# Moving the bias-row, LayerNorm-row and position-table loads of the token phase from the scalar queue to the sync queue, and doing the projection-bias matmul ahead of the rounds

A Trainium2 kernel in raw Bass, reviewed for correctness before it was run.

## The reference

~~~python
import numpy as np
import jax
import jax.numpy as jnp
def _softmax(x, axis=-1):
    return jax.nn.softmax(x, axis=axis)
def _gelu(x):
    return jax.nn.gelu(x, approximate=True)
def _silu(x):
    return jax.nn.silu(x)
def _sigmoid(x):
    return jax.nn.sigmoid(x)
def _layernorm(x, axis=-1, eps=1e-05):
    m = jnp.mean(x, axis=axis, keepdims=True)
    v = jnp.var(x, axis=axis, keepdims=True)
    return (x - m) / jnp.sqrt(v + eps)
def _scatter_add(tgt, idx, src, axis=0):
    return tgt.at[idx].add(src)
def _segment_sum(src, seg, n):
    return jax.ops.segment_sum(src, seg, n)
kernel_name = 'mk_vit_tower_postln_d1_tok_img1024_r4_1adfb1'
def setup_inputs(seed: int=0):
    np.random.seed(seed)
    _w = jnp.asarray
    def _rec_inputs():
        import jax
        import jax.numpy as jnp
        _rk = jax.random.key(seed)
        x = -0.00016672 + 0.999947 * jax.random.normal(jax.random.fold_in(_rk, 1), (64, 3, 96, 96), jnp.float32)
        return x
    x = _rec_inputs()
    def _L0_tok_setup():
        import jax, jax.numpy as jnp
        import numpy as np
        B, C, H, W = (64, 3, 96, 96)
        P = 16
        NP = H // P * (W // P)
        PD = C * P * P
        ED = 256
        NCLS = 1
        def _layernorm(x, g, b, eps=1e-05):
            mu = jnp.mean(x, axis=-1, keepdims=True)
            var = jnp.mean(jnp.square(x - mu), axis=-1, keepdims=True)
            return (x - mu) * jax.lax.rsqrt(var + eps) * g + b
        key = jax.random.key(seed)
        ks = jax.random.split(key, 8)
        x = jax.random.normal(ks[0], (B, C, H, W), dtype=jnp.float32)
        ln1_g = jnp.ones((PD,), jnp.float32)
        ln1_b = jnp.zeros((PD,), jnp.float32)
        W_proj = jax.random.normal(ks[1], (PD, ED), jnp.float32) / np.sqrt(PD)
        b_proj = jnp.zeros((ED,), jnp.float32)
        ln2_g = jnp.ones((ED,), jnp.float32)
        ln2_b = jnp.zeros((ED,), jnp.float32)
        cls_token = jax.random.normal(ks[2], (1, NCLS, ED), jnp.float32)
        pos_emb = jax.random.normal(ks[3], (1, NP + NCLS, ED), jnp.float32)
        return {'x': x, 'ln1_g': ln1_g, 'ln1_b': ln1_b, 'W_proj': W_proj, 'b_proj': b_proj, 'ln2_g': ln2_g, 'ln2_b': ln2_b, 'cls_token': cls_token, 'pos_emb': pos_emb}
    _L0_tok_all = _L0_tok_setup()
    _L0_tok_in = {k: v for k, v in _L0_tok_all.items() if k in ('ln1_g', 'ln1_b', 'W_proj', 'b_proj', 'ln2_g', 'ln2_b', 'cls_token', 'pos_emb')}
    del _L0_tok_all
    def _L0_attn_setup():
        import jax, jax.numpy as jnp
        import numpy as np
        HIDDEN = 256
        HEADS = 16
        HEAD_DIM = HIDDEN // HEADS
        SCALE = HEAD_DIM ** (-0.5)
        key = jax.random.key(seed)
        ks = jax.random.split(key, 9)
        init = 1.0 / np.sqrt(HIDDEN)
        hidden_states = jax.random.normal(ks[0], (8, 256, HIDDEN), dtype=jnp.float32)
        def lin(k):
            kw, kb = jax.random.split(k)
            W = jax.random.uniform(kw, (HIDDEN, HIDDEN), jnp.float32, -init, init)
            b = jax.random.uniform(kb, (HIDDEN,), jnp.float32, -init, init)
            return (W, b)
        Wq, bq = lin(ks[1])
        Wk, bk = lin(ks[2])
        Wv, bv = lin(ks[3])
        Wo, bo = lin(ks[4])
        return {'hidden_states': hidden_states, 'Wq': Wq, 'bq': bq, 'Wk': Wk, 'bk': bk, 'Wv': Wv, 'bv': bv, 'Wo': Wo, 'bo': bo}
    _L0_attn_all = _L0_attn_setup()
    _L0_attn_in = {k: v for k, v in _L0_attn_all.items() if k in ('Wq', 'bq', 'Wk', 'bk', 'Wv', 'bv', 'Wo', 'bo')}
    del _L0_attn_all
    def _L0_ffn_setup():
        import jax, jax.numpy as jnp
        import numpy as np
        NUM_HEADS = 16
        TOP_K = 2
        key = jax.random.key(seed)
        ks = jax.random.split(key, 5)
        B, S, D, E = (4, 512, 256, 8)
        scale = 0.02
        return {'x': jax.random.normal(ks[0], (B, S, D), dtype=jnp.float32), 'W_qkv': jax.random.normal(ks[1], (D, 3 * D), dtype=jnp.float32) * scale, 'b_qkv': jnp.zeros((3 * D,), dtype=jnp.float32), 'W_gate': jax.random.normal(ks[2], (D, E), dtype=jnp.float32) * scale, 'b_gate': jnp.zeros((E,), dtype=jnp.float32), 'W_experts': jax.random.normal(ks[3], (E, D, D), dtype=jnp.float32) * scale, 'b_experts': jnp.zeros((E, D), dtype=jnp.float32)}
    _L0_ffn_all = _L0_ffn_setup()
    _L0_ffn_in = {k: v for k, v in _L0_ffn_all.items() if k in ('W_qkv', 'b_qkv', 'W_gate', 'b_gate', 'W_experts', 'b_experts')}
    del _L0_ffn_all
    return {'x': x, 'L0_tok_ln1_g': _L0_tok_in['ln1_g'], 'L0_tok_ln1_b': _L0_tok_in['ln1_b'], 'L0_tok_W_proj': _L0_tok_in['W_proj'], 'L0_tok_b_proj': _L0_tok_in['b_proj'], 'L0_tok_ln2_g': _L0_tok_in['ln2_g'], 'L0_tok_ln2_b': _L0_tok_in['ln2_b'], 'L0_tok_cls_token': _L0_tok_in['cls_token'], 'L0_tok_pos_emb': _L0_tok_in['pos_emb'], 'L0_attn_Wq': _L0_attn_in['Wq'], 'L0_attn_bq': _L0_attn_in['bq'], 'L0_attn_Wk': _L0_attn_in['Wk'], 'L0_attn_bk': _L0_attn_in['bk'], 'L0_attn_Wv': _L0_attn_in['Wv'], 'L0_attn_bv': _L0_attn_in['bv'], 'L0_attn_Wo': _L0_attn_in['Wo'], 'L0_attn_bo': _L0_attn_in['bo'], 'L0_ffn_W_qkv': _L0_ffn_in['W_qkv'], 'L0_ffn_b_qkv': _L0_ffn_in['b_qkv'], 'L0_ffn_W_gate': _L0_ffn_in['W_gate'], 'L0_ffn_b_gate': _L0_ffn_in['b_gate'], 'L0_ffn_W_experts': _L0_ffn_in['W_experts'], 'L0_ffn_b_experts': _L0_ffn_in['b_experts']}
def reference(x, L0_tok_ln1_g, L0_tok_ln1_b, L0_tok_W_proj, L0_tok_b_proj, L0_tok_ln2_g, L0_tok_ln2_b, L0_tok_cls_token, L0_tok_pos_emb, L0_attn_Wq, L0_attn_bq, L0_attn_Wk, L0_attn_bk, L0_attn_Wv, L0_attn_bv, L0_attn_Wo, L0_attn_bo, L0_ffn_W_qkv, L0_ffn_b_qkv, L0_ffn_W_gate, L0_ffn_b_gate, L0_ffn_W_experts, L0_ffn_b_experts):
    import jax
    import jax.numpy as jnp
    def _L0_tok_ref(x, ln1_g, ln1_b, W_proj, b_proj, ln2_g, ln2_b, cls_token, pos_emb):
        import jax, jax.numpy as jnp
        import numpy as np
        B, C, H, W = (64, 3, 96, 96)
        P = 16
        NP = H // P * (W // P)
        PD = C * P * P
        ED = 256
        NCLS = 1
        def _layernorm(x, g, b, eps=1e-05):
            mu = jnp.mean(x, axis=-1, keepdims=True)
            var = jnp.mean(jnp.square(x - mu), axis=-1, keepdims=True)
            return (x - mu) * jax.lax.rsqrt(var + eps) * g + b
        b = x.shape[0]
        h, w = (H // P, W // P)
        patches = x.reshape(b, C, h, P, w, P)
        patches = patches.transpose(0, 2, 4, 3, 5, 1).reshape(b, h * w, P * P * C)
        z = _layernorm(patches, ln1_g, ln1_b)
        z = jnp.einsum('bnp,pe->bne', z, W_proj) + b_proj
        z = _layernorm(z, ln2_g, ln2_b)
        cls = jnp.broadcast_to(cls_token, (b, NCLS, ED))
        z = jnp.concatenate([cls, z], axis=1)
        z = z + pos_emb
        return z
    def _L0_attn_ref(hidden_states, Wq, bq, Wk, bk, Wv, bv, Wo, bo):
        import jax, jax.numpy as jnp
        import numpy as np
        HIDDEN = 256
        HEADS = 16
        HEAD_DIM = HIDDEN // HEADS
        SCALE = HEAD_DIM ** (-0.5)
        b, s, d = hidden_states.shape
        q = (hidden_states @ Wq.T + bq).reshape(b, s, HEADS, HEAD_DIM)
        k = (hidden_states @ Wk.T + bk).reshape(b, s, HEADS, HEAD_DIM)
        v = (hidden_states @ Wv.T + bv).reshape(b, s, HEADS, HEAD_DIM)
        q = q * SCALE
        scores = jnp.einsum('bqhd,bkhd->bhqk', q, k)
        probs = jax.nn.softmax(scores.astype(jnp.float32), axis=-1).astype(scores.dtype)
        out = jnp.einsum('bhqk,bkhd->bqhd', probs, v).reshape(b, s, d)
        return out @ Wo.T + bo
    def _L0_ffn_ref(x, W_qkv, b_qkv, W_gate, b_gate, W_experts, b_experts):
        import jax, jax.numpy as jnp
        import numpy as np
        NUM_HEADS = 16
        TOP_K = 2
        B, S, D = x.shape
        H = NUM_HEADS
        hd = D // H
        E = W_gate.shape[-1]
        qkv = (x @ W_qkv + b_qkv).reshape(B, S, 3, H, hd)
        q, k, v = (qkv[:, :, 0], qkv[:, :, 1], qkv[:, :, 2])
        attn = jnp.einsum('bqhd,bkhd->bhqk', q, k) / jnp.sqrt(jnp.asarray(hd, x.dtype))
        attn = jax.nn.softmax(attn, axis=-1)
        attn_out = jnp.einsum('bhqk,bkhd->bqhd', attn, v).reshape(B, S, D)
        gate = jax.nn.softmax(x @ W_gate + b_gate, axis=-1)
        top_g, top_i = jax.lax.top_k(gate, TOP_K)
        combine = jnp.sum(jax.nn.one_hot(top_i, E, dtype=x.dtype) * top_g[..., None], axis=2)
        expert_out = jnp.einsum('bsd,edf->bsef', x, W_experts) + b_experts
        moe_out = jnp.einsum('bsef,bse->bsf', expert_out, combine)
        return attn_out + moe_out
    h = _L0_tok_ref(x, L0_tok_ln1_g, L0_tok_ln1_b, L0_tok_W_proj, L0_tok_b_proj, L0_tok_ln2_g, L0_tok_ln2_b, L0_tok_cls_token, L0_tok_pos_emb)
    h = _layernorm(h + _L0_attn_ref(h, L0_attn_Wq, L0_attn_bq, L0_attn_Wk, L0_attn_bk, L0_attn_Wv, L0_attn_bv, L0_attn_Wo, L0_attn_bo), axis=-1)
    h = _layernorm(h + _L0_ffn_ref(h, L0_ffn_W_qkv, L0_ffn_b_qkv, L0_ffn_W_gate, L0_ffn_b_gate, L0_ffn_W_experts, L0_ffn_b_experts), axis=-1)
    return h
_drawn_inputs = setup_inputs
def setup_inputs(seed=0):
    import zlib
    import numpy as np
    out = dict(_drawn_inputs(seed))
    spreads = {'L0_tok_ln1_g': (1.0, 0.2),
     'L0_tok_ln1_b': (0.0, 0.1),
     'L0_tok_b_proj': (0.0, 0.1),
     'L0_tok_ln2_g': (1.0, 0.2),
     'L0_tok_ln2_b': (0.0, 0.1),
     'L0_ffn_b_qkv': (0.0, 0.1),
     'L0_ffn_b_gate': (0.0, 0.1),
     'L0_ffn_b_experts': (0.0, 0.332)}
    factors = {'L0_attn_bq': 23.068, 'L0_attn_bk': 64.0, 'L0_attn_bv': 3.222}
    for name, (base, spread) in spreads.items():
        noise = np.random.default_rng([zlib.crc32(name.encode()), seed]).standard_normal(out[name].shape)
        drawn = base * np.exp(spread * noise) if base else spread * noise
        out[name] = jnp.asarray(drawn.astype(out[name].dtype))
    for name, factor in factors.items():
        out[name] = (out[name] * factor).astype(out[name].dtype)
    return out
~~~

## The kernel before

This version passed the check below.

Parts that the change does not touch are left out, as marked.

~~~python
from contextlib import ExitStack, contextmanager
import concourse.bass as bass
from concourse import mybir
F32 = mybir.dt.float32
F32R = mybir.dt.float32r
U32 = mybir.dt.uint32
ALU = mybir.AluOpType
ACT = mybir.ActivationFunctionType
AX = mybir.AxisListType
P = 128
B, CH, IMG = 64, 3, 96
PATCH = 16
GRID = IMG // PATCH
D = 256
DC = D // P
HEADS, HD = 16, 16
E = 8
EPS = 1e-5
NPOS = GRID * GRID + 1
NPT = GRID * GRID // 2
NT = NPT + 1
NTOK = NPOS * B
HP = GRID // 2
ROWPIX = PATCH * IMG
FC = CH * PATCH * PATCH // P
IG = 8
GC = IG * NPOS
HC = HEADS // DC
UNITS = B // 2 * DC
KEYROWS = 3 * NPOS
VW = HD + 1
QPAD = 64
# ... lines 33 to 66 left out
def rows_of(i, l, per=GRID):
    return B if isinstance(i, int) and i * per + l == NT - 1 else P
def patch_tokens(nc, a, keep):
    h, hT_hi, hT_lo, ps = keep["h"], keep["hT_hi"], keep["hT_lo"], keep["ps"]
    wqkv_hi, wqkv_lo, wo_hi, wo_lo = keep["wqkv_hi"], keep["wqkv_lo"], keep["wo_hi"], keep["wo_lo"]
    ident, bias_col = keep["ident"], keep["bias_col"]
    with phase(nc) as (ctx, taken):
        def sb(name, shape, dt=F32):
            return ctx.enter_context(nc.sbuf_tensor(name, shape, dt))
        def sem(name):
            taken.append(nc.alloc_semaphore(name))
            return taken[-1]
        xs = sb("xs", [P, HP, CH, ROWPIX])
        xn = sb("xn", [P, 2, CH * PATCH * PATCH])
        xT = sb("xT", [P, 2, FC * P])
        zs = sb("zs", [P, 2, D])
        t1 = sb("t1", [P, 2, D])
        hn = sb("hn", [P, 2, D])
        hraw = sb("hraw", [P, 2, D])
        hcls = sb("hcls", [B, 2, D])
        hcls_sum = sb("hcls_sum", [B, D])
        w_raw = sb("w_raw", [P, 4, DC, D])
        wp = sb("wp", [P, 2, CH, D])
        wpg = sb("wpg", [P, 2, CH, D])
        rows12 = sb("rows12", [12, P])
        rows4 = sb("rows4", [4, FC * P // 2])
        gcol = sb("gcol", [P, CH, 4])
        bmat = sb("bmat", [P, FC, P])
        bp_row = sb("bp_row", [P, D])
        zbias = sb("zbias", [P, D])
        g2_row = sb("g2_row", [P, D])
        b2_row = sb("b2_row", [P, D])
        bo_row = sb("bo_row", [P, D])
        stat = sb("stat", [P, 2, CH * 6])
        mv = sb("mv", [P, 2, 2])
        ve = sb("ve", [P, 2])
        sd = sb("sd", [P, 2])
        rstd = sb("rstd", [P, 2])
        nmu = sb("nmu", [P, 2])
        stat2 = sb("stat2", [P, 2, 6])
        mv2 = sb("mv2", [P, 2, 2])
        ve2 = sb("ve2", [P, 2])
        sd2 = sb("sd2", [P, 2])
        rstd2 = sb("rstd2", [P, 2])
        in_x = [sem(f"in_x{r}") for r in range(HP)]
        in_pos = [sem(f"in_pos{r}") for r in range(HP)]
        in_cls, in_rows, in_b, in_w, in_wp = map(sem, ("in_cls", "in_rows", "in_b", "in_w", "in_wp"))
        ident_zero, ident_made, cols_ps, cols_sb = map(sem, ("ident_zero", "ident_made", "cols_ps", "cols_sb"))
        wT_ps, wT_hi, wT_lo, bmat_made, zb_ps, zb_made, gain_made = map(
            sem, ("wT_ps", "wT_hi", "wT_lo", "bmat_made", "zb_ps", "zb_made", "gain_made"))
        table_made, cls_made, cls_ps, cls_raw, cls_hi, cls_out = map(
            sem, ("table_made", "cls_made", "cls_ps", "cls_raw", "cls_hi", "cls_out"))
        carried, carried_pool = sem("carried"), sem("carried_pool")
        statd, aggr, vard, sdev, rsd, nmud, xnd, xT_ps, xTd = map(
            sem, ("statd", "aggr", "vard", "sdev", "rsd", "nmud", "xnd", "xT_ps", "xTd"))
        z_ps, zsd, stat2d, aggr2, var2, sdev2, rsd2, t1d, hnd, h_ps, hrawd, hhi, hlo, hres = map(
            sem, ("z_ps", "zsd", "stat2d", "aggr2", "var2", "sdev2", "rsd2", "t1d", "hnd", "h_ps", "hrawd",
                  "hhi", "hlo", "hres"))
        def xT_bank(r):
            return ps[:, 1024 * r:1024 * r + FC * P]
        def z_bank(r):
            return ps[:, 2048 + 512 * r:2048 + 512 * r + D]
        def h_bank(r):
            return ps[:, 3072 + 512 * r:3072 + 512 * r + D]
        def w_bank(n):
            return ps[:, 3072 + 512 * (n % 2):3072 + 512 * (n % 2) + D]
        def turned(n):
            j, ic = n // DC, n % DC
            if j == 3:
                return wo_hi[:, ic, :], wo_lo[:, ic, :]
            return wqkv_hi[:, ic, j * D:(j + 1) * D], wqkv_lo[:, ic, j * D:(j + 1) * D]
        def weights_of(l):
            return {1: range(0, 3), 2: range(3, 6), 3: range(6, 8)}.get(l, ())
        block = ctx.enter_context(nc.Block())
        @block.sync
        def _(sp):
            for hp in range(HP):
                for c in range(CH):
                    for h2 in range(2):
                        r0 = PATCH * (2 * hp + h2)
                        sp.dma_start(xs[B * h2:B * h2 + B, hp, c, :],
                                     a["x"][:, c, r0:r0 + PATCH, :].rearrange("b r q -> b (r q)")).then_inc(in_x[hp], 16)
                if hp == 0:
                    for j, name in enumerate(("wq", "wk", "wv", "wo")):
                        sp.dma_start(w_raw[:, j, :, :], a[name].rearrange("(c p) n -> p c n", p=P)).then_inc(in_w, 16)
        @block.gpsimd
        def _(pool):
            pool.memset(ident[:, :], 0.0).then_inc(ident_zero, 1)
            pool.wait_ge(ident_zero, 1)
            pool.affine_select(out=ident[:, :], in_=ident[:, :], compare_op=ALU.not_equal, fill=1.0,
                               base=0, pattern=[[-1, P]], channel_multiplier=1).then_inc(ident_made, 1)
            pool.wait_ge(cols_sb, 2)
            pool.wait_ge(in_wp, 16)
            for half in range(2):
                for c in range(CH):
                    pool.tensor_scalar(wpg[:, half, c, :], wp[:, half, c, :], gcol[:, c, half:half + 1], 1.0,
                                       ALU.mult, ALU.mult).then_inc(gain_made, 1)
            def step(i, l):
                if l < HP and live(i, GRID, 2 * l, NPT):
                    for hp in (range(i, i + 1) if isinstance(i, int) else range(1, HP)):
                        pool.wait_ge(in_pos[hp], 32)
                    part = h[:, ds((i * GRID + 2 * l) * D, 2 * D)].rearrange("p (w d) -> p w d", d=D)
                    pool.tensor_tensor(part, part, b2_row[:, :].unsqueeze(1).to_broadcast([P, 2, D]),
                                       ALU.add).then_inc(table_made, 1)
                if isinstance(i, int) and i == 0 and l == 4:
                    pool.wait_ge(in_rows, 64)
                    pool.wait_ge(cls_made, 1)
                    pool.tensor_tensor(h[0:B, NPT * D:NT * D], hcls_sum[:, :], bo_row[0:B, :], ALU.add).then_inc(cls_out, 1)
                    pool.wait_ge(cls_raw, 1)
                    pool.wait_ge(cls_hi, 1)
                    pool.tensor_tensor(tile_cols(hT_lo, HP, 0), by_tile(hraw[:, 0, 0:DC * B]),
                                       tile_cols(hT_hi, HP, 0).bitcast(F32), ALU.subtract).then_inc(cls_out, 1)
                if live(i, GRID, l - 4, NPT):
                    r, n = (l - 4) % 2, i * GRID + (l - 4)
                    wait(pool, hnd, n + 1)
                    alone(pool, carried_pool)
                    pool.tensor_tensor(h[:, ds(n * D, D)], hn[:, r, :], bo_row[:, :], ALU.add).then_inc(hres, 1)
                if live(i, GRID, l - 5, NPT):
                    r, n = (l - 5) % 2, i * GRID + (l - 5)
                    wait(pool, hrawd, n + 1)
                    wait(pool, hhi, n + 1)
                    pool.tensor_tensor(tile_cols(hT_lo, i, l - 5), by_tile(hraw[:, r, :]),
                                       tile_cols(hT_hi, i, l - 5).bitcast(F32), ALU.subtract).then_inc(hlo, 1)
            rounds(pool, HP, GRID, 5, step)
        @block.scalar
        def _(act):
            act.dma_start(rows12[0:2, :], a["bq"].rearrange("(c p) -> c p", p=P)).then_inc(in_b, 16)
            act.dma_start(rows12[2:4, :], a["bk"].rearrange("(c p) -> c p", p=P)).then_inc(in_b, 16)
            act.dma_start(rows12[4:6, :], a["bv"].rearrange("(c p) -> c p", p=P)).then_inc(in_b, 16)
            act.dma_start(rows12[6:12, :], a["b_qkv"].rearrange("(c p) -> c p", p=P)).then_inc(in_b, 16)
            act.dma_start(rows4[0:2, :], a["ln1_g"].rearrange("(h f) -> h f", h=2)).then_inc(in_b, 16)
            act.dma_start(rows4[2:4, :], a["ln1_b"].rearrange("(h f) -> h f", h=2)).then_inc(in_b, 16)
            act.dma_start(wp[:, :, :, :],
                          a["w_proj"].rearrange("(h p c) n -> p h (c n)", h=2, c=CH).rearrange(
                              "p h (c n) -> p h c n", c=CH)).then_inc(in_wp, 16)
            for row, name in ((bp_row, "b_proj"), (g2_row, "ln2_g"), (b2_row, "ln2_b"), (bo_row, "bo")):
                act.dma_start(row[:, :], a[name].partition_broadcast(P)).then_inc(in_rows, 16)
            act.dma_start(hcls[:, 0, :], a["pos"][0, 0, :].partition_broadcast(B)).then_inc(in_cls, 16)
            act.dma_start(hcls[:, 1, :], a["cls"][0, 0, :].partition_broadcast(B)).then_inc(in_cls, 16)
            for hp in range(HP):
                for h2 in range(2):
                    s = 1 + 2 * GRID * hp + GRID * h2
                    act.dma_start(h[B * h2:B * h2 + B, hp * GRID * D:(hp + 1) * GRID * D],
                                  a["pos"][0, s:s + GRID, :].rearrange("s d -> (s d)").partition_broadcast(B)
                                  ).then_inc(in_pos[hp], 16)
            def step(i, l):
                if live(i, GRID, l - 1, NPT):
                    r, n = (l - 1) % 2, i * GRID + (l - 1)
                    hp, w = i + (l - 1) // GRID, (l - 1) % GRID
                    wait(act, nmud, n + 1)
                    wait(act, xT_ps, n - 1)
                    src = xs[:, ds(hp, 1), :, :].rearrange("p o c (y w q) -> p (o c) y w q", w=GRID, q=PATCH)
                    act.activation(xn[:, r, :].rearrange("p (c y q) -> p c y q", c=CH, q=PATCH), src[:, :, :, w, :],
                                   ACT.Identity, bias=nmu[:, r:r + 1], scale=rstd[:, r:r + 1]).then_inc(xnd, 1)
                if live(i, GRID, l - 2, NPT):
                    r, n = (l - 2) % 2, i * GRID + (l - 2)
                    wait(act, xT_ps, n + 1)
                    wait(act, z_ps, n - 1)
                    act.activation(xT[:, r, :], xT_bank(r), ACT.Copy).then_inc(xTd, 1)
                if live(i, GRID, l - 5, NPT):
                    r, n = (l - 5) % 2, i * GRID + (l - 5)
                    wait(act, h_ps, n + 1)
                    wait(act, hlo, n)
                    wait(act, cls_out, 2)
                    act.activation(hraw[:, r, :], h_bank(r), ACT.Copy).then_inc(hrawd, 1)
                    act.activation(tile_cols(hT_hi, i, l - 5), by_tile(h_bank(r)), ACT.Copy).then_inc(hhi, 1)
                if live(i, GRID, l - 3, NPT):
                    r, n = (l - 3) % 2, i * GRID + (l - 3)
                    wait(act, var2, n + 1)
                    wait(act, rsd2, n - 1)
                    act.activation(sd2[:, r:r + 1], ve2[:, r:r + 1], ACT.Sqrt).then_inc(sdev2, 1)
                if isinstance(i, int) and i == 0:
                    for n in weights_of(l):
                        act.wait_ge(wT_ps, n + 1)
                        act.activation(turned(n)[0], w_bank(n), ACT.Copy).then_inc(wT_hi, 1)
                    if l == 3:
                        act.wait_ge(cls_ps, 1)
                        act.activation(hraw[:, 0, 0:DC * B], h_bank(0)[:, 0:DC * B], ACT.Copy).then_inc(cls_raw, 1)
                        act.activation(tile_cols(hT_hi, HP, 0), by_tile(h_bank(0)[:, 0:DC * B]), ACT.Copy).then_inc(cls_hi, 1)
                if live(i, GRID, l, NPT):
                    r, n = l % 2, i * GRID + l
                    wait(act, vard, n + 1)
                    wait(act, rsd, n - 1)
                    act.activation(sd[:, r:r + 1], ve[:, r:r + 1], ACT.Sqrt).then_inc(sdev, 1)
            rounds(act, HP, GRID, 5, step)
        @block.tensor
        def _(pe):
            pe.wait_ge(ident_made, 1)
            pe.wait_ge(in_b, 96)
            pe.transpose(ps[:, 3584:3596], rows12[:, :], ident[0:12, 0:12])
            for c in range(CH):
                last = pe.transpose(ps[:, 3600 + 4 * c:3604 + 4 * c], rows4[:, c:FC * P // 2:CH], ident[0:4, 0:4])
            last.then_inc(cols_ps, 1)
            def step(i, l):
                if live(i, GRID, l - 2, NPT):
                    r, n = (l - 2) % 2, i * GRID + (l - 2)
                    wait(pe, xTd, n + 1)
                    wait(pe, zsd, n - 1)
                    if isinstance(i, int) and i == 0:
                        pe.wait_ge(gain_made, FC)
                        if l == 3:
                            pe.wait_ge(zb_made, 1)
                    for f in range(FC):
                        last = pe.matmul(z_bank(r), xT[:, r, f * P:(f + 1) * P], wpg[:, f % 2, f // 2, :],
                                         start=(f == 0), stop=(f == FC - 1))
                    last.then_inc(z_ps, 1)
                if live(i, GRID, l - 1, NPT):
                    r, n = (l - 1) % 2, i * GRID + (l - 1)
                    wait(pe, xnd, n + 1)
                    wait(pe, xTd, n - 1)
                    for f in range(FC):
                        last = pe.transpose(xT_bank(r)[:, f * P:(f + 1) * P], xn[:, r, f * P:(f + 1) * P], ident[:, :])
                    last.then_inc(xT_ps, 1)
                if isinstance(i, int) and i == 0:
                    if l == 1:
                        pe.wait_ge(bmat_made, FC)
                        pe.wait_ge(in_wp, 16)
                        for f in range(FC):
                            last = pe.matmul(z_bank(1), bmat[:, f, :], wp[:, f // CH, f % CH, :], start=(f == 0),
                                             stop=(f == FC - 1))
                        last.then_inc(zb_ps, 1)
                    for n in weights_of(l):
                        j, ic = n // DC, n % DC
                        pe.wait_ge(in_w, 64)
                        if n == 1:
                            pe.wait_ge(cols_sb, 2)
                        wait(pe, wT_hi, n - 1)
                        wait(pe, wT_lo, n - 1)
                        for oc in range(DC):
                            last = pe.transpose(w_bank(n)[:, P * oc:P * (oc + 1)], w_raw[:, j, oc, ic * P:(ic + 1) * P],
                                                ident[:, :])
                        last.then_inc(wT_ps, 1)
                    if l == 3:
                        pe.wait_ge(cls_made, 1)
                        pe.wait_ge(wT_lo, 7)
                        pe.wait_ge(wT_hi, 7)
                        for c in range(DC):
                            last = pe.transpose(h_bank(0)[:, c * B:(c + 1) * B], hcls_sum[:, c * P:(c + 1) * P],
                                                ident[0:B, 0:B])
                        last.then_inc(cls_ps, 1)
                if live(i, GRID, l - 4, NPT):
                    r, n = (l - 4) % 2, i * GRID + (l - 4)
                    wait(pe, hnd, n + 1)
                    wait(pe, hhi, n - 1)
                    wait(pe, cls_hi, 1)
                    wait(pe, wT_lo, 8)
                    for c in range(DC):
                        last = pe.transpose(h_bank(r)[:, c * P:(c + 1) * P], hn[:, r, c * P:(c + 1) * P], ident[:, :])
                    last.then_inc(h_ps, 1)
            rounds(pe, HP, GRID, 5, step)
        @block.vector
        def _(dve):
            dve.wait_ge(cols_ps, 1)
            dve.tensor_copy(bias_col[:, :], ps[:, 3584:3596]).then_inc(cols_sb, 1)
            dve.tensor_copy(gcol[:, :, :], ps[:, 3600:3612].rearrange("p (c f) -> p c f", f=4)).then_inc(cols_sb, 1)
            dve.wait_ge(cols_sb, 2)
            for f in range(FC):
                dve.tensor_copy(bmat[:, f, :], gcol[:, f % CH, 2 + f // CH:3 + f // CH].to_broadcast([P, P])
                                ).then_inc(bmat_made, 1)
            def step(i, l):
                now, nrm, z, fin = (live(i, GRID, l - lag, NPT) for lag in (0, 1, 3, 4))
                n, r = i * GRID + l, l % 2
                n1, r1 = i * GRID + (l - 1), (l - 1) % 2
                n3, r3 = i * GRID + (l - 3), (l - 3) % 2
                n4, r4 = i * GRID + (l - 4), (l - 4) % 2
                if nrm:
                    wait(dve, sdev, n1 + 1)
                    wait(dve, xnd, n1 - 1)
                    dve.reciprocal(rstd[:, r1:r1 + 1], sd[:, r1:r1 + 1]).then_inc(rsd, 1)
                if fin:
                    wait(dve, sdev2, n4 + 1)
                    wait(dve, hnd, n4 - 1)
                    dve.reciprocal(rstd2[:, r4:r4 + 1], sd2[:, r4:r4 + 1]).then_inc(rsd2, 1)
                if nrm:
                    wait(dve, rsd, n1 + 1)
                    dve.tensor_scalar(nmu[:, r1:r1 + 1], mv[:, r1, 0:1], rstd[:, r1:r1 + 1], -1.0, ALU.mult,
                                      ALU.mult).then_inc(nmud, 1)
                if fin:
                    wait(dve, hnd, n4 - 1)
                    dve.scalar_tensor_tensor(out=t1[:, r4, :], in0=zs[:, r4, :], scalar=mv2[:, r4, 0:1],
                                             in1=g2_row[:, :], op0=ALU.subtract, op1=ALU.mult).then_inc(t1d, 1)
                if z:
                    wait(dve, z_ps, n3 + 1)
                    wait(dve, t1d, n3 - 1)
                    dve.tensor_tensor(zs[:, r3, :], z_bank(r3), zbias[:, :], ALU.add).then_inc(zsd, 1)
                if fin:
                    wait(dve, t1d, n4 + 1)
                    wait(dve, rsd2, n4 + 1)
                    if l % 2 == 0:
                        wait(dve, table_made, i * HP + (l - 4) // 2 + 1)
                    wait(dve, h_ps, n4 - 1)
                    wait(dve, hres, n4 - 1)
                    dve.scalar_tensor_tensor(out=hn[:, r4, :], in0=t1[:, r4, :], scalar=rstd2[:, r4:r4 + 1],
                                             in1=h[:, ds(n4 * D, D)], op0=ALU.mult, op1=ALU.add).then_inc(hnd, 1)
                if z:
                    wait(dve, zsd, n3 + 1)
                    wait(dve, aggr2, n3 - 1)
# ... lines 364 to 369 left out
                if now:
                    if isinstance(i, int):
                        dve.wait_ge(in_x[i], 16 * 2 * CH)
                    elif l == 0:
                        for hp in range(1, HP):
                            dve.wait_ge(in_x[hp], 16 * 2 * CH)
                    wait(dve, aggr, n - 1)
                    alone(dve, carried)
                    src = xs[:, ds(i, 1), :, :].rearrange("p o c (y w q) -> p (o c) y w q", w=GRID, q=PATCH)
                    for c in range(CH):
                        dve.bn_stats(stat[:, r, 6 * c:6 * c + 6], src[:, c, :, l, :]).then_inc(statd, 1)
                if z:
# ... lines 382 to 384 left out
                if now:
                    wait(dve, statd, CH * n + CH)
                    wait(dve, nmud, n - 1)
                    alone(dve, carried)
# ... lines 389 to 392 left out
                if isinstance(i, int) and i == 0:
# ... lines 394 to 396 left out
                    if l == 2:
                        dve.wait_ge(zb_ps, 1)
                        dve.wait_ge(in_rows, 64)
                        dve.tensor_tensor(zbias[:, :], z_bank(1), bp_row[:, :], ALU.add).then_inc(zb_made, 1)
                        dve.wait_ge(zb_made, 1)
                    for n in weights_of(l):
                        hi, lo = turned(n)
                        dve.wait_ge(wT_hi, n + 1)
                        dve.tensor_tensor(lo, w_bank(n), hi.bitcast(F32), ALU.subtract).then_inc(wT_lo, 1)
            rounds(dve, HP, GRID, 5, step)
def attention(nc, a, keep, first):
    hT_hi, hT_lo, ps = keep["hT_hi"], keep["hT_lo"], keep["ps"]
# ... lines 409 to 411 left out
    PER = 2 * IG
    AHEAD = IG
    ROUNDS = UNITS // PER
    TAIL = AHEAD + 10
    FREE = 4
    CHUNKS = (2, 3, 0, 1, 4, 5)
    with phase(nc) as (ctx, taken):
        def sb(name, shape, dt=F32):
            return ctx.enter_context(nc.sbuf_tensor(name + tag, shape, dt))
        def sem(name):
            taken.append(nc.alloc_semaphore(name + tag))
# ... lines 423 to 430 left out
        PW = HC * NPOS + NPOS
# ... lines 432 to 508 left out
        @block.sync
        def _(sp):
            if first:
                for e in range(E):
                    if e >= 2:
                        sp.wait_ge(exp_lo, e - 1)
                    sp.dma_start(raw[:, e % 2, :].rearrange("p (c n) -> p c n", c=DC),
                                 a["w_exp"][e].rearrange("(c p) n -> p c n", p=P)).then_inc(in_exp[e % 2], 16)
            else:
                sp.wait_ge(y_zero, 1)
                rows = y[:, :].rearrange("r (p d) -> r p d", d=D)
                left = a["left"].rearrange("(p m) s d -> m s p d", m=2)
                for im in range(2):
                    for s0, s1 in ((0, 1), (1, NPOS)):
                        sp.dma_start(rows[QPAD * im + s0:QPAD * im + s1, :, :], left[im, s0:s1, :, :]).then_inc(in_y, 16)
        @block.scalar
        def _(act):
# ... lines 526 to 569 left out
        def _(pe):
            def step(i, l):
                if live(i, PER, l - AHEAD, UNITS):
# ... lines 573 to 581 left out
                    for im in range(2):
                        b = ((l % IG) // 2) * 2 + im
                        q0 = c * GC + b * NPOS
                        last = pe.matmul(s_bank(r)[QPAD * im:QPAD * im + QPAD, :], qT[:, st, q0:q0 + QPAD],
                                         kbd[:, st, c, :, b * NPOS:(b + 1) * NPOS], start=True, stop=True)
                    last.then_inc(s_ps, 1)
                if l % IG < 6 and live(i, 2, l // IG, IG):
                    g, m, j = 2 * i + l // IG, l % IG, CHUNKS[l % IG]
                    wait(pe, qkv_sb, 6 * g + m - (isinstance(i, int) and g == 0))
                    terms = [(w, x, c) for w, x in ((wqkv_hi, hT_hi), (wqkv_lo, hT_hi), (wqkv_hi, hT_lo)) for c in range(DC)]
                    for m, (w, x, c) in enumerate(terms):
                        rhs = x[:, c * NTOK:(c + 1) * NTOK].rearrange("p (s b) -> p s b", b=B)[:, :, ds(IG * g, IG)]
                        last = pe.matmul(qkv_bank(i, l), w[:, c, j * P:(j + 1) * P], rhs,
                                         start=(m == 0), stop=(m == len(terms) - 1))
                    last.then_inc(qkv_ps, 1)
                if l % 2 == 0 and live(i, PER // 2, (l - AHEAD) // 2, B // 2):
                    p, st = i * (PER // 2) + (l - AHEAD) // 2, ((l - AHEAD) // IG) % 2
# ... lines 599 to 601 left out
                    for im in range(2):
                        b = ((l % IG) // 2) * 2 + im
                        for c in range(DC):
                            v0 = (c * IG + b) * KEYROWS
                            last = pe.transpose(v_bank[:, im * D + c * P:im * D + (c + 1) * P],
                                                vT[:, st, v0:v0 + KEYROWS], ident[:, :])
                    last.then_inc(v_ps, 1)
                if live(i, PER, l - AHEAD - 2, UNITS):
                    n, r = i * PER + (l - AHEAD - 2), (l - 2) % 2
                    wait(pe, exp_made, n + 1)
                    wait(pe, pT_sb, n - 1)
                    for t in range(3):
                        last = pe.transpose(pT_bank(r)[:, t * P:(t + 1) * P],
                                            prob[:, (l - 2) % 4, t * KEYROWS:(t + 1) * KEYROWS], ident[:, :])
                    last.then_inc(pT_ps, 1)
                if live(i, PER, l - AHEAD - 3, UNITS):
                    n, r, c = i * PER + (l - AHEAD - 3), (l - 3) % 2, (l - 3) % 2
# ... lines 619 to 623 left out
                    for t in range(3):
                        heads = min(3, HC - 3 * t)
                        h0 = HC * c + 3 * t
                        for im in range(2):
                            v0 = (HEADS * im + h0) * VW
                            last = pe.matmul(o_bank[QPAD * im:QPAD * im + QPAD, h0 * VW:(h0 + heads) * VW],
                                             pT[:, r, t * P + QPAD * im:t * P + QPAD * im + QPAD],
                                             vbd[:, pr, v0:v0 + heads * VW], start=True, stop=True)
                    last.then_inc(o_ps, 1)
                if first and l % 2 == 1 and live(i, PER // 2, (l - AHEAD - 5) // 2, B // 2):
                    p, r = i * (PER // 2) + (l - AHEAD - 5) // 2, ((l - AHEAD - 5) // 2) % 2
                    wait(pe, o_made, p + 1)
                    wait(pe, oT_sb, 2 * p)
                    for c in range(DC):
                        last = pe.transpose(oT_bank[:, c * P:(c + 1) * P], osb[:, r, c * P:(c + 1) * P], ident[:, :])
                    last.then_inc(oT_ps, 1)
            rounds(pe, ROUNDS, PER, TAIL, step)
        @block.vector
# ... lines 642 to 732 left out
RSQRT = 14
def norm_and_experts(nc, a, keep):
# ... lines 735 to 737 left out
    with phase(nc) as (ctx, taken):
        def sb(name, shape, dt=F32):
            return ctx.enter_context(nc.sbuf_tensor(name, shape, dt))
        def sem(name):
            taken.append(nc.alloc_semaphore(name))
# ... lines 743 to 790 left out
        DIRECT, SCALED = (0, 1, None, 4, 5), (2, 3, 6, 7)
# ... lines 792 to 798 left out
        SPLIT, WO, TURN, GATE, EXPERTS, TOTAL = 0, 1, 2, 3, 4, 5
        def cols(ap, m):
            return ap.rearrange("p (c h b) -> p c h b", c=DC, b=B)[:, :, 0:m // B, :]
        FREE = 32
        block = ctx.enter_context(nc.Block())
        @block.sync
        def _(sp):
            for r in range(2):
                sp.sem_inc(stored[r], FREE)
            sp.dma_start(wg_raw[:, :, :], a["w_gate"].rearrange("(c p) e -> p c e", p=P)).then_inc(in_g, 16)
            sp.dma_start(bg_row[:, :], a["b_gate"].partition_broadcast(P)).then_inc(in_g, 16)
            sp.dma_start(be[:, :], a["b_exp"]).then_inc(in_be, 16)
            sp.dma_start(w2_raw[:, :, :], a["w_qkv"].rearrange("(c p) n -> p c n", p=P)).then_inc(in_w2, 16)
            def store(i, l):
                if live(i, GRID, l, NT):
                    r, n = l % 2, i * GRID + l
                    wait(sp, totald, n + 1)
                    if isinstance(i, int) and n == NPT:
                        sp.dma_start(a["left"][:, 0, :], total[0:B, r, :]).then_inc(stored[r], 16)
                        return
                    for h2 in range(2):
                        s = 2 * GRID * i + (1 + GRID * h2 + l)
                        sp.dma_start(a["left"][:, ds(s, 1), :].rearrange("b o d -> b (o d)"),
                                     total[B * h2:B * h2 + B, r, :]).then_inc(stored[r], 16)
            rounds(sp, HP, GRID, 1, store)
            sp.wait_ge(stored[0], FREE + 16 * (NPT + 1))
            sp.wait_ge(stored[1], FREE + 16 * NPT)
        @block.gpsimd
        def _(pool):
            pool.iota(iota8[:, :], pattern=[[1, E]], base=0, channel_multiplier=0,
                      allow_small_or_imprecise_dtypes=True).then_inc(iota_made, 1)
            def step(i, l):
# ... lines 831 to 864 left out
                if on2:
                    add_scaled(3)
            rounds(pool, HP, GRID, EXPERTS + 1, step)
        @block.scalar
        def _(act):
# ... lines 870 to 916 left out
            act.activation(wg_hi[:, :, :], wg_raw[:, :, :], ACT.Copy).then_inc(wg_h, 1)
            rounds(act, HP, GRID, EXPERTS + 1, step)
        @block.tensor
        def _(pe):
            pe.wait_ge(wg_l, 1)
            pe.wait_ge(in_be, 16)
            def product(out, x, r, m, pair, w0, w1, sem):
# ... lines 924 to 926 left out
                for j, (xx, ww, c) in enumerate(terms):
                    last = pe.matmul(out, xx[:, r, c * P:c * P + m], ww[:, c, w0:w1], start=(j == 0),
                                     stop=(j == len(terms) - 1))
                last.then_inc(sem, 1)
            def step(i, l):
                on, n, m, k = tile(i, l, WO)
# ... lines 933 to 957 left out
                if ont:
# ... lines 959 to 961 left out
                    for c in range(DC):
                        last = pe.transpose(t_bank[:, c * P:c * P + mt], hn[0:mt, kt % 3, c * P:(c + 1) * P],
                                            ident[0:mt, 0:mt])
                    last.then_inc(t_ps, 1)
                if on2:
                    experts(1)
# ... lines 968 to 973 left out
                    experts(3)
            rounds(pe, HP, GRID, EXPERTS + 1, step)
        @block.vector
        def _(dve):
# ... lines 978 to 980 left out
            def step(i, l):
# ... lines 982 to 1053 left out
                if on4:
                    r4 = k4 % 2
                    wait(dve, directd, 5 * n4 + 5)
                    wait(dve, sumd, 4 * n4 + 4)
                    wait(dve, stored[r4], FREE + 32 * (i * HP + k4 // 2))
                    dve.tensor_tensor(total[0:m4, r4, :], direct[0:m4, r4, :], summed[0:m4, r4, :], ALU.add).then_inc(totald, 1)
                newton(1)
# ... lines 1061 to 1106 left out
                if on2:
                    add_direct(3)
                    add_direct(4)
            rounds(dve, HP, GRID, TOTAL + 1, step)
def last_norm(nc, a, keep):
    y, mean, var = keep["y"], keep["ymean"], keep["yvar"]
    NP, PARTS = B // 2, 4
    with phase(nc) as (ctx, taken):
        def sb(name, shape, dt=F32):
            return ctx.enter_context(nc.sbuf_tensor(name, shape, dt))
        def sem(name):
            taken.append(nc.alloc_semaphore(name))
# ... lines 1119 to 1145 left out
        @block.sync
        def _(sp):
            rows = y[:, :].rearrange("r (p d) -> r p d", d=D)
            out = a["out"].rearrange("(p m) s d -> m s p d", m=2)
            for part in range(PARTS):
                p0, p1 = part * NP // PARTS, (part + 1) * NP // PARTS
                for k in range(2):
                    sp.wait_ge(yd[k], p1 // 2)
                for im in range(2):
                    sp.dma_start(out[im, 1:NPOS, p0:p1, :], rows[QPAD * im + 1:QPAD * im + NPOS, p0:p1, :]).then_inc(stored, 16)
            for im in range(2):
                sp.dma_start(out[im, 0:1, :, :], rows[QPAD * im:QPAD * im + 1, :, :]).then_inc(stored, 16)
            sp.wait_ge(stored, 16 * (2 * PARTS + 2))
def vit_layer(nc, a):
    with ExitStack() as ctx:
        def sb(name, shape, dt=F32):
            return ctx.enter_context(nc.sbuf_tensor(name, shape, dt))
        keep = {
# ... lines 1164 to 1172 left out
            "ps": ctx.enter_context(nc.psum_tensor("ps", [P, 8 * 512], F32)),
        }
        patch_tokens(nc, a, keep)
        with ExitStack() as inner:
            keep["attn"] = inner.enter_context(nc.sbuf_tensor("attn", [P, DC * NTOK], F32))
            keep["we_hi"] = inner.enter_context(nc.sbuf_tensor("we_hi", [P, DC, E * D], F32R))
            keep["we_lo"] = inner.enter_context(nc.sbuf_tensor("we_lo", [P, DC, E * D], F32R))
# ... lines 1180 to 1186 left out
_INS = {"x": "x", "L0_tok_ln1_g": "ln1_g", "L0_tok_ln1_b": "ln1_b", "L0_tok_W_proj": "w_proj",
        "L0_tok_b_proj": "b_proj", "L0_tok_ln2_g": "ln2_g", "L0_tok_ln2_b": "ln2_b", "L0_tok_cls_token": "cls",
        "L0_tok_pos_emb": "pos", "L0_attn_Wq": "wq", "L0_attn_bq": "bq", "L0_attn_Wk": "wk", "L0_attn_bk": "bk",
        "L0_attn_Wv": "wv", "L0_attn_bv": "bv", "L0_attn_Wo": "wo", "L0_attn_bo": "bo", "L0_ffn_W_qkv": "w_qkv",
        "L0_ffn_b_qkv": "b_qkv", "L0_ffn_W_gate": "w_gate", "L0_ffn_b_gate": "b_gate",
        "L0_ffn_W_experts": "w_exp", "L0_ffn_b_experts": "b_exp"}
def kernel(**inputs):
# ... lines 1194 to 1199 left out
    for name, short in _INS.items():
        arr = _np.ascontiguousarray(inputs[name])
        arrays[f"in_{name}_dram"] = arr
        args[short] = nc.dram_tensor(f"in_{name}_dram", arr.shape, _mybir.dt.from_np(arr.dtype),
                                     kind="ExternalInput").ap()
    args["out"] = nc.dram_tensor("out_0_dram", (B, NPOS, D), _mybir.dt.float32, kind="ExternalOutput").ap()
    args["left"] = nc.dram_tensor("left", (B, NPOS, D), _mybir.dt.float32, kind="Internal").ap()
# ... lines 1207 to 1210 left out
~~~

## The change

The change takes twelve loads off the scalar engine so that it reaches its first activations sooner. The small bias and LayerNorm rows go to the head of the sync queue, and each pair of position-table loads follows the image rows of its own round. The six-matmul product of the first LayerNorm's bias with the projection weights moves out of round 0 into the tensor engine's prologue, where it can run while the first patches are still being normalised.

~~~diff
--- before.py
+++ after.py
@@ -139,8 +139,14 @@
             return {1: range(0, 3), 2: range(3, 6), 3: range(6, 8)}.get(l, ())
         block = ctx.enter_context(nc.Block())
         @block.sync
         def _(sp):
+            sp.dma_start(rows12[0:2, :], a["bq"].rearrange("(c p) -> c p", p=P)).then_inc(in_b, 16)
+            sp.dma_start(rows12[2:4, :], a["bk"].rearrange("(c p) -> c p", p=P)).then_inc(in_b, 16)
+            sp.dma_start(rows12[4:6, :], a["bv"].rearrange("(c p) -> c p", p=P)).then_inc(in_b, 16)
+            sp.dma_start(rows12[6:12, :], a["b_qkv"].rearrange("(c p) -> c p", p=P)).then_inc(in_b, 16)
+            sp.dma_start(rows4[0:2, :], a["ln1_g"].rearrange("(h f) -> h f", h=2)).then_inc(in_b, 16)
+            sp.dma_start(rows4[2:4, :], a["ln1_b"].rearrange("(h f) -> h f", h=2)).then_inc(in_b, 16)
             for hp in range(HP):
                 for c in range(CH):
                     for h2 in range(2):
                         r0 = PATCH * (2 * hp + h2)
@@ -148,8 +154,13 @@
                                      a["x"][:, c, r0:r0 + PATCH, :].rearrange("b r q -> b (r q)")).then_inc(in_x[hp], 16)
                 if hp == 0:
                     for j, name in enumerate(("wq", "wk", "wv", "wo")):
                         sp.dma_start(w_raw[:, j, :, :], a[name].rearrange("(c p) n -> p c n", p=P)).then_inc(in_w, 16)
+                for h2 in range(2):
+                    s = 1 + 2 * GRID * hp + GRID * h2
+                    sp.dma_start(h[B * h2:B * h2 + B, hp * GRID * D:(hp + 1) * GRID * D],
+                                  a["pos"][0, s:s + GRID, :].rearrange("s d -> (s d)").partition_broadcast(B)
+                                  ).then_inc(in_pos[hp], 16)
         @block.gpsimd
         def _(pool):
             pool.memset(ident[:, :], 0.0).then_inc(ident_zero, 1)
             pool.wait_ge(ident_zero, 1)
@@ -189,27 +200,15 @@
                                        tile_cols(hT_hi, i, l - 5).bitcast(F32), ALU.subtract).then_inc(hlo, 1)
             rounds(pool, HP, GRID, 5, step)
         @block.scalar
         def _(act):
-            act.dma_start(rows12[0:2, :], a["bq"].rearrange("(c p) -> c p", p=P)).then_inc(in_b, 16)
-            act.dma_start(rows12[2:4, :], a["bk"].rearrange("(c p) -> c p", p=P)).then_inc(in_b, 16)
-            act.dma_start(rows12[4:6, :], a["bv"].rearrange("(c p) -> c p", p=P)).then_inc(in_b, 16)
-            act.dma_start(rows12[6:12, :], a["b_qkv"].rearrange("(c p) -> c p", p=P)).then_inc(in_b, 16)
-            act.dma_start(rows4[0:2, :], a["ln1_g"].rearrange("(h f) -> h f", h=2)).then_inc(in_b, 16)
-            act.dma_start(rows4[2:4, :], a["ln1_b"].rearrange("(h f) -> h f", h=2)).then_inc(in_b, 16)
             act.dma_start(wp[:, :, :, :],
                           a["w_proj"].rearrange("(h p c) n -> p h (c n)", h=2, c=CH).rearrange(
                               "p h (c n) -> p h c n", c=CH)).then_inc(in_wp, 16)
             for row, name in ((bp_row, "b_proj"), (g2_row, "ln2_g"), (b2_row, "ln2_b"), (bo_row, "bo")):
                 act.dma_start(row[:, :], a[name].partition_broadcast(P)).then_inc(in_rows, 16)
             act.dma_start(hcls[:, 0, :], a["pos"][0, 0, :].partition_broadcast(B)).then_inc(in_cls, 16)
             act.dma_start(hcls[:, 1, :], a["cls"][0, 0, :].partition_broadcast(B)).then_inc(in_cls, 16)
-            for hp in range(HP):
-                for h2 in range(2):
-                    s = 1 + 2 * GRID * hp + GRID * h2
-                    act.dma_start(h[B * h2:B * h2 + B, hp * GRID * D:(hp + 1) * GRID * D],
-                                  a["pos"][0, s:s + GRID, :].rearrange("s d -> (s d)").partition_broadcast(B)
-                                  ).then_inc(in_pos[hp], 16)
             def step(i, l):
                 if live(i, GRID, l - 1, NPT):
                     r, n = (l - 1) % 2, i * GRID + (l - 1)
                     hp, w = i + (l - 1) // GRID, (l - 1) % GRID
@@ -256,8 +255,14 @@
             pe.transpose(ps[:, 3584:3596], rows12[:, :], ident[0:12, 0:12])
             for c in range(CH):
                 last = pe.transpose(ps[:, 3600 + 4 * c:3604 + 4 * c], rows4[:, c:FC * P // 2:CH], ident[0:4, 0:4])
             last.then_inc(cols_ps, 1)
+            pe.wait_ge(bmat_made, FC)
+            pe.wait_ge(in_wp, 16)
+            for f in range(FC):
+                last = pe.matmul(z_bank(1), bmat[:, f, :], wp[:, f // CH, f % CH, :], start=(f == 0),
+                                 stop=(f == FC - 1))
+            last.then_inc(zb_ps, 1)
             def step(i, l):
                 if live(i, GRID, l - 2, NPT):
                     r, n = (l - 2) % 2, i * GRID + (l - 2)
                     wait(pe, xTd, n + 1)
@@ -277,15 +282,8 @@
                     for f in range(FC):
                         last = pe.transpose(xT_bank(r)[:, f * P:(f + 1) * P], xn[:, r, f * P:(f + 1) * P], ident[:, :])
                     last.then_inc(xT_ps, 1)
                 if isinstance(i, int) and i == 0:
-                    if l == 1:
-                        pe.wait_ge(bmat_made, FC)
-                        pe.wait_ge(in_wp, 16)
-                        for f in range(FC):
-                            last = pe.matmul(z_bank(1), bmat[:, f, :], wp[:, f // CH, f % CH, :], start=(f == 0),
-                                             stop=(f == FC - 1))
-                        last.then_inc(zb_ps, 1)
                     for n in weights_of(l):
                         j, ic = n // DC, n % DC
                         pe.wait_ge(in_w, 64)
                         if n == 1:
~~~

## The check

The check is the build for the chip, then a run in the instruction-level simulator with its race detector on. The run must end, and the outputs must be finite and agree with the reference within bounds. The ways it can end:

A. it passes
B. a data race: two accesses to the same memory (SBUF, PSUM or DRAM) that nothing orders, a PSUM bank conflict among them
C. a semaphore race: a wait that different increments can meet, or an increment or clear that is not ordered with a wait and can change what the wait sees
D. deadlock or hang: instructions wait on each other for ever, whether the build finds the cycle, the simulator stops, or the run times out
E. NaN or inf turns up in an output or on the way
F. wrong values: finite, but they differ from the reference by more than the check allows
G. a read of memory that was never written or still holds another tile's data, or an access out of bounds
H. the build refuses the kernel: no space, an operand or instruction that the hardware rules do not allow, or a check of the builder such as low-precision accumulation
I. the chip stops the program with an error

## The review, before the run

**Moved matmul (PE).** `z_bank(1)` covers columns 2560–2815, which is bank 5. The prologue transposes write columns 3584–3611, in bank 7. Nothing else touches bank 5 before DVE reads it at `l == 2` behind `dve.wait_ge(zb_ps, 1)`. PE first overwrites it for n = 1 at `l == 3`, behind `pe.wait_ge(zb_made, 1)`. Safe.

**Deadlock.** PE raises `cols_ps` before it waits for `bmat_made`. DVE needs only `cols_ps` and its own `cols_sb` to make the FC = 6 copies, all before its rounds. `in_wp` comes from ACT's first DMA, and SP waits on nothing in this phase. No cycle.

**Counts.**
- `in_b`: 6 × 16 = 96, and PE waits for 96.
- `in_pos[hp]`: 2 × 16 = 32, and Pool waits for 32.
- `in_x[hp]`: 6 × 16 = 96, unchanged.
- `in_w` 64 and `in_rows` 64, unchanged.

Every one of these waits asks for the full total, so no partial count is ambiguous.

**Shapes and numerics.** The moved DMAs have identical access patterns, and the matmuls keep their operands, order and start/stop flags. `rows12` and `rows4` are read only by PE after `in_b`. The `h` slices are disjoint and are read after `in_pos`.

**Ordering that the old queue gave for free.** Each row loaded under `in_rows` has to be matched to its first reader.
- `bp_row`: DVE at `l == 2`, after `dve.wait_ge(in_rows, 64)`. Safe.
- `g2_row`: DVE's `t1` step from l = 4, later in the same stream. Safe.
- `bo_row`: Pool at l = 4, after `pool.wait_ge(in_rows, 64)`. Safe.
- `b2_row`: Pool's table step under `if l < HP`, so at l = 0, 1 and 2 of round 0. It runs `pool.tensor_tensor(part, part, b2_row[:, :].unsqueeze(1)...` after only `pool.wait_ge(in_pos[hp], 32)`.

Pool's `in_rows` wait comes at l = 4, after all three of round 0's reads of `b2_row`. Pool's earlier waits are `ident_zero`, `cols_sb` 2 and `in_wp` 16. `cols_sb` leads back through DVE and PE to `in_b`, which is now on SP. `in_wp` belongs to the DMA issued on ACT before the row loads, so it says nothing about them.

Before the change, the position loads were issued on ACT after the `b2_row` load. Having `in_pos[0]` at 32 therefore covered `b2_row` through the order of one queue, and that version passed the detector. Now `in_pos[0]` is raised by DMAs on SP, and SP never waits for anything from ACT. No chain joins the ACT write of `b2_row` to Pool's read.

The Trainium skill's page "DMA: Bandwidth & Descriptors" says that the completion semaphore is the ordering an author has, and that nothing orders DMAs across the engines. The semaphore for this row is `in_rows`, and Pool does not wait on it in time.

**Symptom.** On SP, `in_pos[0]` follows six small rows, six image loads of 64 × 6144 B (about 2.4 MB) and four weight loads (1 MB). On ACT, `b2_row` follows `wp` (0.79 MB) and two 128 KB rows. `b2_row` will very likely have landed before Pool reads it, so values should be right and no NaN should appear. What remains is an unordered DMA write and engine read of the same SBUF bytes, which the race detector exists to report.

The place that deserves the least trust is Pool's `b2_row` read at l = 0. Adding `pool.wait_ge(in_rows, 64)` ahead of `rounds` would close it.

Chances: A 8%, B 84%, C 2%, D 1%, E 1%, F 1%, G 2%, H 0.5%, I 0.5%.

Forecast: B.

## The result

The version failed with a data race.

~~~text
RaceCondition: Single-core race (core 0)
READ(b2_row) without proper synchronization with prior op WRITE(b2_row) that updates in_rows to 48, but this READ only waited on in_rows >= 0. The prior op is SDMA packets on HWDGE queue of Activation (qActDynamicHW) engines 0,1,2,3,4,5,6,7,8,9,10,11,12,13,14,15 (#3 on engine 0).
Prior Instruction I-324 : ACT DMACopy out=[dt.float32@b2_row_set:[[256, 128], [1, 256]]] in=[dt.float32@in_L0_tok_ln2_b_dram_set:[[0, 128], [1, 256]]] queue=qActDynamicHW mode=Copy oob_is_err=True cce_op=AluOpType.bypass single_packet=False ant_dge_precooked=True  update:S[in_rows]+=16
Current Instruction I-102 :  PL TensorTensor wait:S[in_pos0]>=32 out=[dt.float32@h_set:[[4864, 128], [1, 512]]] in=[dt.float32@h_set:[[4864, 128], [1, 512]], dt.float32@b2_row_set:[[256, 128], [0, 2], [1, 256]]] op=AluOpType.add  update:S[table_made]++1
~~~

## The repair

A later version passed the same check. Against the failing version:

~~~diff
--- before.py
+++ after.py
@@ -166,27 +166,27 @@
             pool.wait_ge(ident_zero, 1)
             pool.affine_select(out=ident[:, :], in_=ident[:, :], compare_op=ALU.not_equal, fill=1.0,
                                base=0, pattern=[[-1, P]], channel_multiplier=1).then_inc(ident_made, 1)
             pool.wait_ge(cols_sb, 2)
             pool.wait_ge(in_wp, 16)
             for half in range(2):
                 for c in range(CH):
                     pool.tensor_scalar(wpg[:, half, c, :], wp[:, half, c, :], gcol[:, c, half:half + 1], 1.0,
                                        ALU.mult, ALU.mult).then_inc(gain_made, 1)
+            pool.wait_ge(in_rows, 64)
             def step(i, l):
                 if l < HP and live(i, GRID, 2 * l, NPT):
                     for hp in (range(i, i + 1) if isinstance(i, int) else range(1, HP)):
                         pool.wait_ge(in_pos[hp], 32)
                     part = h[:, ds((i * GRID + 2 * l) * D, 2 * D)].rearrange("p (w d) -> p w d", d=D)
                     pool.tensor_tensor(part, part, b2_row[:, :].unsqueeze(1).to_broadcast([P, 2, D]),
                                        ALU.add).then_inc(table_made, 1)
                 if isinstance(i, int) and i == 0 and l == 4:
-                    pool.wait_ge(in_rows, 64)
                     pool.wait_ge(cls_made, 1)
                     pool.tensor_tensor(h[0:B, NPT * D:NT * D], hcls_sum[:, :], bo_row[0:B, :], ALU.add).then_inc(cls_out, 1)
                     pool.wait_ge(cls_raw, 1)
                     pool.wait_ge(cls_hi, 1)
                     pool.tensor_tensor(tile_cols(hT_lo, HP, 0), by_tile(hraw[:, 0, 0:DC * B]),
                                        tile_cols(hT_hi, HP, 0).bitcast(F32), ALU.subtract).then_inc(cls_out, 1)
                 if live(i, GRID, l - 4, NPT):
                     r, n = (l - 4) % 2, i * GRID + (l - 4)
                     wait(pool, hnd, n + 1)
~~~

## Which parts matter

Each of these was run through the same check:

- only the part of the repair at lines 175 to 175 (from `def step(i, l):`) of the failing version: passed the check
- only the part of the repair at lines 183 to 183 (from `pool.wait_ge(in_rows, 64)`) of the failing version: failed with a data race, as before

## Why

The fault is a data race on `b2_row` between an ACT-issued load and a Pool read.

**Writer.** ACT's row loop loads `bp_row`, `g2_row`, `b2_row` and `bo_row`, each raising `in_rows` by 16. `b2_row` is third, so its load brings the semaphore to 3 × 16 = 48. That is the message's "updates in_rows to 48".

**Reader.** Pool adds `b2_row` into the position table under `if l < HP and live(i, GRID, 2 * l, NPT):`. In round 0 this happens at l = 0, 1 and 2, behind only `pool.wait_ge(in_pos[hp], 32)` with hp = 0. Pool's one `pool.wait_ge(in_rows, 64)` stands under `l == 4`, after all three reads. Hence "this READ only waited on in_rows >= 0", and the printed wait is `S[in_pos0]>=32`. All three trips carry that wait, so the message does not say which trip it stopped at.

**What the change took away.** Before it, ACT issued the position loads after the `b2_row` load. When `in_pos[0]` reached 32, the row load ahead of it in the same queue was covered, and the detector accepted that. The change issues the position loads from SP. SP waits on nothing in this phase, so `in_pos[0]` now carries no news from ACT.

Pool's other earlier waits do not help:

- `in_wp` belongs to the ACT DMA issued before the row loads.
- `cols_sb` leads back through DVE and PE to `in_b`, whose loads are also on SP now.
- `ident_zero` is Pool's own.

So no chain joins the write to the read. The missing `in_rows` wait was already missing in the earlier version. The move removed the accident of queue order that stood in for it.

**The repair.** The runs of parts decide. The added `pool.wait_ge(in_rows, 64)` ahead of `step` (line 175) passes alone. It makes Pool wait for all four row loads in full before any table add. The value 64 is the semaphore's total, so no partial count is ambiguous. This is a true ordering edge between the writing DMA and the reading engine, so it cures the race and does not merely quiet the detector.

The deletion of the wait at `l == 4` (line 183) alone still fails with a data race as before. It only drops a wait that line 175 makes redundant, since Pool passes line 175 first in the same stream. `bo_row`, read at `l == 4` and later, is then covered by line 175 too.

The rest of the change was left in place by the repair and passes with it: the moved `in_b` loads, the position loads on SP and the earlier `z_bank(1)` product.

**Not settled.** No run shows whether values would have been wrong, because the detector stopped the run first. Putting the position loads back on ACT would presumably also restore the old order; not run.

## On a chip

It could do harm: Pool may read `b2_row` before the load has landed and add stale bytes into the position table, giving wrong values with no error. The page "DMA: Bandwidth & Descriptors" gives the completion semaphore as the ordering an author has, and Pool does not wait on it in time. By the byte counts in the code the row load would probably finish before `in_pos[0]` reaches 32, so the harm would probably be rare; nothing shown measures it on a chip.

## The review in hindsight

The review forecast B and named the buffer, both instructions and the fix that was later made. The deciding step was its section on ordering "that the old queue gave for free". There it matched each of the four rows to its first reader and found that Pool's `in_rows` wait comes "after all three of round 0's reads of `b2_row`". It then followed Pool's other waits back to their sources (`in_wp`, `cols_sb`, `in_pos`) and found none that led to the row loads, which the message confirms.

One step is looser than it should be. The review says the old version covered `b2_row` "through the order of one queue" and then cites the skill's rule without reconciling the two. The same page says that completion is not FIFO per issuing engine. The old order can be defended more exactly: a 128-partition row load and a 64-partition position load each use 16 engines, and each engine's increment lands only after that engine's earlier writes. This does not affect the forecast.

## What to carry to other kernels

When a DMA is moved to another issuing engine, list every consumer that waited on its semaphore and ask which other loads that wait covered through queue order alone. For each buffer still loaded by the old queue, find the wait on its own semaphore, or on a chain that leads back to it, and check that it stands before the first read in the reader's stream, not merely somewhere in it. Prefer an explicit wait for the full count of the buffer's own semaphore, placed before the first read, since it does not lean on which queue issued some other load; check too that no other DMA in flight can fill that count.
